# A change to a kernel

A Trainium2 kernel in raw Bass. Each change is traced through the code before it is run; then its result is given, and at the end why.

## The inputs

From the reference program:

~~~python
kernel_name = 'mk_prb_d1_jaxref_r8_7a434a'
_drawn_inputs = setup_inputs
def setup_inputs(seed: int=0):
    np.random.seed(seed)
    _w = jnp.asarray
    def _L0_attn_setup():
        import jax, jax.numpy as jnp
        import numpy as np
        B, N, D = (8, 128, 512)
        H = 8
        HEAD_DIM = D // H
        E = HEAD_DIM // H
        key = jax.random.key(seed)
        ks = jax.random.split(key, 7)
        s = 0.02
        return {'x': jax.random.normal(ks[0], (B, N, D), dtype=jnp.float32), 'Wqk_w': jax.random.normal(ks[1], (2 * HEAD_DIM, D), dtype=jnp.float32) * s, 'Wqk_b': jnp.zeros((2 * HEAD_DIM,), dtype=jnp.float32), 'Wv_w': jax.random.normal(ks[2], (HEAD_DIM, D), dtype=jnp.float32) * s, 'Wv_b': jnp.zeros((HEAD_DIM,), dtype=jnp.float32), 'Wo_w': jax.random.normal(ks[3], (D, HEAD_DIM), dtype=jnp.float32) * s, 'Wo_b': jnp.zeros((D,), dtype=jnp.float32)}
    _L0_attn_in = _L0_attn_setup()
    def _L0_ffn_setup():
        import jax, jax.numpy as jnp
        import numpy as np
        TOP_K = 2
        key = jax.random.key(seed)
        k0, k1, k2 = jax.random.split(key, 3)
        B, S, D, H, E = (4, 256, 512, 512, 8)
        sc = 1.0 / np.sqrt(D).astype(np.float32)
        x = jax.random.normal(k0, (B, S, D), dtype=jnp.float32)
        W_gate = jax.random.normal(k1, (D, E), dtype=jnp.float32) * sc
        b_gate = jnp.zeros((E,), dtype=jnp.float32)
        W_e = jax.random.normal(k2, (E, D, H), dtype=jnp.float32) * sc
        b_e = jnp.zeros((E, H), dtype=jnp.float32)
        return {'x': x, 'W_gate': W_gate, 'b_gate': b_gate, 'W_e': W_e, 'b_e': b_e}
    _L0_ffn_in = _L0_ffn_setup()
    _d = {'L0_attn_x': _L0_attn_in['x'], 'L0_attn_Wqk_w': _L0_attn_in['Wqk_w'], 'L0_attn_Wqk_b': _L0_attn_in['Wqk_b'], 'L0_attn_Wv_w': _L0_attn_in['Wv_w'], 'L0_attn_Wv_b': _L0_attn_in['Wv_b'], 'L0_attn_Wo_w': _L0_attn_in['Wo_w'], 'L0_attn_Wo_b': _L0_attn_in['Wo_b'], 'L0_ffn_W_gate': _L0_ffn_in['W_gate'], 'L0_ffn_b_gate': _L0_ffn_in['b_gate'], 'L0_ffn_W_e': _L0_ffn_in['W_e'], 'L0_ffn_b_e': _L0_ffn_in['b_e']}
    _x0 = _d['L0_attn_x']
    _d['L0_attn_x'] = jax.random.normal(jax.random.fold_in(jax.random.key(seed), 1), (4, 512, 512), dtype=_x0.dtype)
    del _x0
    return _d
def setup_inputs(seed=0):
    import zlib
    import numpy as np
    out = dict(_drawn_inputs(seed))
    spreads = {'L0_attn_Wqk_b': (0.0, 0.8),
     'L0_attn_Wv_b': (0.0, 0.8),
     'L0_attn_Wo_b': (0.0, 0.1),
     'L0_ffn_b_gate': (0.0, 0.1),
     'L0_ffn_b_e': (0.0, 0.1)}
    factors = {'L0_attn_Wqk_w': 8.0, 'L0_attn_Wv_w': 8.0, 'L0_attn_Wo_w': 8.0}
    for name, (base, spread) in spreads.items():
        noise = np.random.default_rng([zlib.crc32(name.encode()), seed]).standard_normal(out[name].shape)
        drawn = base * np.exp(spread * noise) if base else spread * noise
        out[name] = jnp.asarray(drawn.astype(out[name].dtype))
    for name, factor in factors.items():
        out[name] = (out[name] * factor).astype(out[name].dtype)
    return out
~~~

## The kernel

This version passes the check below. Parts that the changes do not touch are left out, as marked.

~~~python
from contextlib import ExitStack
import concourse.bass as bass
from concourse import mybir
F32 = mybir.dt.float32
F32R = mybir.dt.float32r
BF16 = mybir.dt.bfloat16
F16 = mybir.dt.float16
I32 = mybir.dt.int32
U32 = mybir.dt.uint32
ALU = mybir.AluOpType
ACT = mybir.ActivationFunctionType
AX = mybir.AxisListType
P = 128
B, N, D = 4, 512, 512
T = B * N
NT = T // P
KC = D // P
H, HE = 8, 8
HD = H * HE
G = 2
HG = H // G
NE, F = 8, 512
QT = N // P
NS = (2 * T + NE * (P - 1)) // P
NSE = NS + NS % 2
NC = 2 * NT
EPS = 1e-5
BY_128 = 1.5 * 2.0 ** 30
VC = HE + 1
V0 = 2 * HD
GC = V0 + H * VC
PW = GC + NE
RI = 6
RW = 5
RING = 3
GROUPS = ((0, 2), (2, 4), (4, 6), (6, 8), (8, 12), (12, 16))
RX = 14
XF = 12
LATE = 4
NW = 2 * LATE
SCALES_AT = {0: 4, 2: 5}
SPLIT_STEP = dict(zip((5, 7, 9, 11, 13, 15), range(NW - 2)))
W_STEP = {0: 0, 1: 1, 3: 2, 5: 3, 7: 4, 9: 5, 11: 6, 12: 7}
LATE_STEP = {13: (LATE,), 14: (LATE + 1,), 15: (LATE + 2, LATE + 3)}
TOPS_AT = {8: (0,), **{i: (2 * i - 17, 2 * i - 16) for i in range(9, NT)}}
AFTER = NE - 1
K_LAY, Q_LAY = (0, 1, 1, 1), (0, 2, 0, 2)
FREE_0, FREE_1 = NT, 2 * NT
SCORES_AT = 5, 21
FIRST_UNIT_AT = NS - 2
assert SCORES_AT[0] + H * QT // 2 <= SCORES_AT[1] and SCORES_AT[1] + H * QT // 2 <= FIRST_UNIT_AT
FIRST_HALF, HALVES = 2, 48
BY_ROWS = [(b, g) for b in range(B - 1) for g in range(G)]
def attention_and_experts(nc, x, wqk, bqk, wv, bv, wo, bo, wg, bg, we, be, out):
    x_rows = x.rearrange("b n d -> (b n) d")
    out_rows = out.rearrange("b n d -> (b n) d")
    xn_dram = nc.dram_tensor("xn_rows", (T, D), F32).ap()
    y_dram = nc.dram_tensor("expert_rows", (NS * P, F), F32).ap()
    ctx = ExitStack()
    with ctx:
        def sb(name, shape, dt, where=ctx):
            return where.enter_context(nc.sbuf_tensor(name, shape, dt))
        def sem(name):
            return ctx.enter_context(nc.semaphore(name))
# ... lines 65 to 67 left out
        before = sb("before", [P, P], BF16, const_era)
# ... lines 69 to 94 left out
        row_in = sb("row_in", [P, RI, D], F32, rows_era)
# ... lines 96 to 104 left out
        ecol = sb("ecol", [P, 4, NE], F32, rout)
# ... lines 106 to 153 left out
        ps_l = ctx.enter_context(nc.psum_tensor("ps_l", [P, 4, 512], F32))
        ps_r = ctx.enter_context(nc.psum_tensor("ps_r", [P, RING, 512], F32))
        ps_o = ctx.enter_context(nc.psum_tensor("ps_o", [P, 512], F32))
# ... lines 157 to 170 left out
        dve_step = sem("dve_step")
# ... lines 172 to 192 left out
        counted = sem("counted")
        experts_known = sem("experts_known")
        hot_ready = sem("hot_ready")
        pairs_ready = sem("pairs_ready")
# ... lines 197 to 228 left out
        def first_values(b):
            return v_first[:, b - 1] if b else v_first_0[:]
        def second_values(b):
            return v_second[:, QT * (b - 1):QT * b] if b else v_second_0[:]
        def unit_jobs(b, u):
            plan = {(0, 2): [("max", 1, 1)], (0, 3): [("k", 3, 0)], (0, 4): [("k", 3, 1)], (0, 5): [("q", 3, 0)], (0, 7): [("q", 3, 1)],
                    (1, 0): [("max", 2, 0)], (2, 0): [("max", 2, 1)], (2, 5): [("max", 3, 0)], (3, 2): [("max", 3, 1)]}.get((b, u), [])
            if b == B - 1:
                return plan + {2: [("o", b - 1, 0)], 3: [("turn", b - 1, 0)], 4: [("out", b - 1, 0), ("out", b - 1, 1)],
                               5: [("out", b - 1, 2)], 6: [("out", b - 1, 3), ("o", b, 0)]}.get(u, [])
            last = {2: [("o", b - 1, 0)], 3: [("turn", b - 1, 0)], 4: [("out", b - 1, 0)], 5: [("out", b - 1, 1)],
                    6: [("out", b - 1, 2)], 7: [("out", b - 1, 3)]}.get(u, [])
            return plan + (last if b >= 1 else [])
        def tile_jobs(n):
            return {14: [("max", 0, 0)], 18: [("k", 1, 0), ("k", 1, 1)],
                    20: [("q", 1, 0), ("q", 1, 1)], 22: [("max", 0, 1)], 30: [("max", 1, 0)], 32: [("k", 2, 0), ("k", 2, 1)],
                    34: [("q", 2, 0), ("q", 2, 1)], FIRST_UNIT_AT: [("first", 0, j) for j in range(HG)]}.get(n, [])
        def batch_scores(b, first, count):
            return [("score", b, HG * (a // (HG * QT)) + a % HG, a // HG % QT) for a in range(first, first + count)]
        def tile_scores(n):
            for b in range(2):
                k = n - SCORES_AT[b]
                if 0 <= k < H * QT // 2 and k % 2 == 0:
                    return batch_scores(b, 2 * k, HG)
            return []
        def tile_maxima(n):
            for b in range(2):
                k = n - SCORES_AT[b]
                if 0 <= k < H * QT // 2:
                    return batch_scores(b, 2 * k, 2)
            return []
        def spread_scores():
            halves = [[] for t in range(2 * 2 * HG * B)]
            left = [("score", b, g * HG + j, i) for b in range(2, B) for g in range(G) for i in range(QT) for j in range(HG)]
            for k in range(HALVES):
                t = FIRST_HALF + k
                for n in range(2 * H * QT * k // HALVES, 2 * H * QT * (k + 1) // HALVES):
                    taken = [item[2] % HG for item in halves[t]] + [2 * (t % 2), 2 * (t % 2) + 1]
                    item = [item for item in left if item[2] % HG not in taken][0]
                    left.remove(item)
                    halves[t].append(item)
            return halves
        half_scores = spread_scores()
        TAIL = ("o", 0), ("o", 1), ("turn", 0), ("out", 0), ("turn", 1), ("out", 1), ("out", 2), ("out", 3)
        LAST = 2 * HG * B - 1
# ... lines 274 to 286 left out
        KEPT = ("k", "q", "max", "turn", "first")
# ... lines 288 to 292 left out
        def ring_bank(item):
            return ps_r[:, in_bank[item], :] if in_bank[item] < RING else ps_o[:]
        def wait_kept(eng, item):
            if item[0] in KEPT:
                eng.wait_ge(freed_by_act, act_no[item] + 1)
            else:
                eng.wait_ge(freed_by_dve, dve_no[item] + 1)
        def wait_bank(eng, item):
            for other in user_before[item]:
                wait_kept(eng, other)
        def wait_moved(eng, b, g):
            eng.wait_ge(max_moved, 16 * 2 * QT * (G * b + g + 1))
        def wait_filled(eng, job):
            eng.wait_ge(misc_filled, misc_no[job] + 1)
        def wait_tail(eng, kind, part):
            eng.wait_ge(misc_filled, len(misc_no) + TAIL.index((kind, part)) + 1)
        def logit_pair(half):
            return (ps_t, ps_y)[half]
        def last_sums(part):
            return (ps_o[:], ps_r[:, RING - 1, :])[part]
        def tail_bank(i):
            return (ps_l[:, 2, :], ps_r[:, 2, :], ps_o[:], ps_l[:, 3, :])[i]
        def v_columns(ap):
            return ap[:, :, V0:GC].rearrange("p c (h e) -> p c h e", e=VC)
        ramp_ps, lower_ps = ps_t[:, 0, 0:NSE], ps_t[:, 0, NE * NE:2 * NE * NE].rearrange("p (e f) -> p e f", e=NE)
        pairs_ps, tokens_ps = ps_t[:, 0, P:2 * P], ps_t[:, 0, 3 * P + 2 * NC:3 * P + 3 * NC]
        ramp_pairs = pairs_ps.bitcast(F16).rearrange("p (c k) -> p c k", k=2)
        token_pairs = tokens_ps[:, 0:NC // 2].bitcast(F16).rearrange("p (j k) -> p j k", k=2)
        place = ps_t[:, 0, 2 * P:2 * P + NT * NE].rearrange("p (i e) -> p i e", e=NE)
        slot_f = ps_t[:, 0, 3 * P:3 * P + NC].rearrange("p (r i) -> p r i", r=2)
        assert NSE <= NE * NE and 2 * NE * NE <= P and NT * NE <= P and T <= 2 ** 11 and (NT - 2) % 2 == 0
        slot_t = ps_t[:, 0, 3 * P + NC:3 * P + 2 * NC].rearrange("p (r i) -> p r i", r=2)
        wp_ps = ps_r[:, 0:2, :].rearrange("p a (c n) -> p (a c) n", c=2)[:, :, 0:3 * HD]
        def x_buf(i):
            at = i % RX
            if at < RI:
                return row_in[:, at, :]
            return w_split[:, NE - 1, (at - RI) // KC, (at - RI) % KC, :].bitcast(F32)
        def x_landed(eng, i):
            eng.wait_ge(x_in[i % RX], 16 * (i // RX + 1))
        gate_ps = ps_y[:, 0, 0:KC * NE]
        gate_t = gate_ps.rearrange("p (e c) -> p c e", c=KC)
        wo_ps = ps_t[:, 1, :].rearrange("k (c p) -> k c p", c=KC)
        bias_ps = ps_y[:, 1, 0:PW]
        gate_raw = w_split[0:KC, NE - 2, 1, 0:2, :].bitcast(F32).rearrange("c a n -> c (a n)")
        bias_row = w_split[0:1, NE - 2, 1, 2, 0:PW].bitcast(F32)
        one_row = w_split[0:1, NE - 2, 1, 3, 0:P].bitcast(F32)
        def by_columns(w):
            return w[:].rearrange("k (p c) -> k c p", c=KC)
        def weight_buf(n):
            return w_split[:, NE - 2, 0, n, :].bitcast(F32)
        def norm_group(i):
            return [first <= i < end for first, end in GROUPS].index(True)
        def lay_out(eng, step, steps, b, which):
            s, first, hi_at, lo_at, laid = ((0, 0.0, (2, 10), 18, q_laid[b]) if which == "q" else
                                            (1, 1.0, (2, 18), 10, k_laid[b]))
            exact = proj[:, QT * b:QT * (b + 1), 0:2 * HD].rearrange("p i (h e s) -> p i h e s", e=HE, s=2)[:, :, :, :, s]
            heads = lay[(Q_LAY if which == "q" else K_LAY)[b]][:].rearrange("p i (h c) -> p i h c", c=32)
            for at in hi_at:
                eng.tensor_copy(heads[:, :, :, at:at + HE].bitcast(F32R), exact).then_inc(step, 1)
            eng.memset(heads[:, :, :, 0:2], first).then_inc(step, 1)
            steps[0] += 3
            eng.wait_ge(step, steps[0])
            eng.tensor_tensor(heads[:, :, :, lo_at:lo_at + HE], exact, heads[:, :, :, hi_at[0]:hi_at[0] + HE],
                              ALU.subtract).then_inc(laid, 1)
        block = ctx.enter_context(nc.Block())
        @block.sync
        def _(sp):
            def load_x(i):
                if i >= RX:
                    sp.wait_ge(xn_made, i - RX + 1)
                sp.dma_start(x_buf(i), x_rows[i * P:(i + 1) * P, :]).then_inc(x_in[i % RX], 16)
            def load_w(c):
                if c >= RW:
                    sp.wait_ge(w_hi_made, c - RW + 1)
                e, half = divmod(c, 2)
                src = we[e].rearrange("(c p) h -> p c h", p=P)[:, 2 * half:2 * half + 2, :]
                sp.dma_start(w_split[:, e, 1, 2 * half:2 * half + 2, :].bitcast(F32), src).then_inc(w_in[c % RW], 16)
            def load_late(e):
                if e == NE - 1:
                    sp.wait_ge(xn_made, RX)
                sp.dma_start(w_split[:, e, 1, :, :].bitcast(F32), we[e].rearrange("(c p) h -> p c h", p=P)).then_inc(late_in[e - LATE], 16)
            for i in range(XF):
                load_x(i)
            for i in range(NT):
                sp.wait_ge(xn_made, i + 1)
                sp.dma_start(xn_dram[i * P:(i + 1) * P, :], row_mid[:, i % 4, :]).then_inc(xn_out[i % 4], 16)
                if i + XF < NT:
                    load_x(i + XF)
                if i in W_STEP:
                    load_w(W_STEP[i])
                for e in LATE_STEP.get(i, ()):
                    load_late(e)
            def load_bias_e(k):
                es = slice(NE // 2 * k, NE // 2 * (k + 1))
                sp.dma_start(bias_e[:, es, :], be[es, :].rearrange("(a e) h -> a e h", a=1).to_broadcast([P, NE // 2, F])).then_inc(bias_e_in[k], 16)
            sp.wait_ge(projected, NT)
            sp.wait_ge(proj_kept, NT)
            load_bias_e(0)
            sp.wait_ge(rows_turned, 2)
            load_bias_e(1)
            def move_max(b, g):
                if (b, g) != (0, 0):
                    sp.wait_ge(max_moved, 16 * 2 * QT * (G * b + g))
                wait_kept(sp, ("max", b, g))
                for s in range(2):
                    for i in range(QT):
                        rows = slice((s * QT + i) * HG, (s * QT + i + 1) * HG)
                        sp.dma_start(q_t[b][s:P:32, g, i * P:(i + 1) * P].bitcast(F32), max_rows[rows, g, :].bitcast(F32)).then_inc(max_moved, 16)
            MOVES_AT = {15: (0, 0), 23: (0, 1), 31: (1, 0)}
            for n in range(NS):
                sp.wait_ge(y_done, n + 1)
                sp.dma_start(y_dram[n * P:(n + 1) * P, :], row_mid[:, n % 4, :]).then_inc(y_out[n % 4], 16)
                if n in MOVES_AT:
                    move_max(*MOVES_AT[n])
            def load_acc(i):
                sp.dma_start(acc[:, i, :], x_rows[i * P:(i + 1) * P, :]).then_inc(acc_in[i], 16)
            def store(i):
                if i < NT - QT:
                    wait_kept(sp, ("out", i // QT, i % QT))
                elif i < NT - 1:
                    sp.wait_ge(res_made, i - (NT - QT) + 1)
                else:
                    sp.wait_ge(last_made, 1)
                sp.dma_start(out_rows[i * P:(i + 1) * P, :], res[:, i % 4, :]).then_inc(res_out[i % 4], 16)
            sp.wait_ge(y_made, NS)
            for i in range(QT):
                load_acc(i)
            move_max(1, 1)
            for i in range(QT, NT):
                load_acc(i)
            move_max(2, 0)
            for i in range(NT):
                if i == QT:
                    move_max(2, 1)
                store(i)
            for s in range(4):
                sp.wait_ge(res_out[s], 16 * NT // 4)
        @block.gpsimd
        def _(pool):
            steps = [0]
            def link(ins):
                steps[0] += 1
                ins.then_inc(pool_step, 1)
                pool.wait_ge(pool_step, steps[0])
            link(pool.memset(ident[:], 0.0))
            pool.affine_select(out=ident[:], in_=ident[:], compare_op=ALU.not_equal, fill=1.0, base=0,
                               pattern=[[-1, P]], channel_multiplier=1).then_inc(consts_ready, 1)
            pool.memset(eps_t[:], EPS).then_inc(consts_ready, 1)
            link(pool.memset(ones[:], 1.0))
            pool.affine_select(out=before[:], in_=ones[:], compare_op=ALU.is_gt, fill=0.0, base=0,
                               pattern=[[1, P]], channel_multiplier=-1).then_inc(consts_ready, 1)
            link(pool.iota(ramp_i[:], pattern=[[1, P]], base=0, channel_multiplier=0))
            pool.tensor_copy(ramp[:], ramp_i[:]).then_inc(consts_ready, 1)
            pool.iota(token_i[:], pattern=[[0, 2], [P, NT]], base=0, channel_multiplier=1).then_inc(consts_ready, 1)
            link(pool.memset(lower[:], 1.0))
            pool.affine_select(out=lower[:], in_=lower[:], compare_op=ALU.is_gt, fill=0.0, base=0,
                               pattern=[[1, NE], [-1, NE]], channel_multiplier=0).then_inc(consts_ready, 1)
            def root(g):
                ts = slice(*GROUPS[g])
                pool.wait_ge(var_ready, g + 1)
                link(pool.tensor_scalar(small[:, 0, ts], mv[:, ts, 1], EPS, None, ALU.add))
                pool.tensor_tensor(small[:, 2, ts], small[:, 0, ts], small[:, 4, ts], ALU.pow).then_inc(root_ready, 1)
            def pool_scales(g):
                ts = slice(*GROUPS[g])
                mean, d, r, a, s = mv[:, ts, 0], small[:, 0, ts], small[:, 2, ts], small[:, 1, ts], small[:, 3, ts]
                pool.wait_ge(var_ready, g + 1)
                link(pool.tensor_scalar(d, mv[:, ts, 1], EPS, None, ALU.add))
                link(pool.tensor_tensor(r, d, small[:, 4, ts], ALU.pow))
                link(pool.tensor_tensor(a, r, d, ALU.mult))
                link(pool.tensor_tensor(d, a, r, ALU.mult))
                link(pool.tensor_scalar(a, d, 0.5, -1.5, ALU.mult, ALU.add))
                link(pool.tensor_tensor(s, a, r, ALU.mult))
                pool.tensor_tensor(small[:, 6, ts], mean, s, ALU.mult).then_inc(norm_ready, 1)
                pool.tensor_scalar(small[:, 5, ts], s, -1.0, None, ALU.mult).then_inc(norm_ready, 1)
            def low_half(c):
                e, half = divmod(c, 2)
                pool.wait_ge(w_in[c % RW], 16 * (c // RW + 1))
                pool.wait_ge(w_hi_made, c + 1)
                cs = slice(2 * half, 2 * half + 2)
                pool.tensor_tensor(w_split[:, e, 1, cs, :], w_split[:, e, 1, cs, :].bitcast(F32), w_split[:, e, 0, cs, :].bitcast(F32),
                                   ALU.subtract).then_inc(w_lo_made, 1)
            for w in (wp_hi, wp_lo):
                pool.memset(v_columns(w[:])[:, :, :, HE].bitcast(F32), 0.0).then_inc(sums_ready, 1)
            pool.memset(bias_row[:, V0:GC].rearrange("p (h e) -> p h e", e=VC)[:, :, HE], float(HD) ** 0.5).then_inc(sums_ready, 1)
            pool.memset(one_row, 1.0).then_inc(sums_ready, 1)
            link(pool.memset(small[:, 4, :], -0.5))
            root(0)
            root(1)
            pool_scales(2)
            pool_scales(3)
            pool.wait_ge(wo_in, 16)
            pool.tensor_copy(weight_buf(2).rearrange("p (c r k) -> p c r k", c=KC, r=2),
                             weight_buf(3)[:, 0:KC * HD].rearrange("p (c k) -> p c k", c=KC).unsqueeze(2).to_broadcast([P, KC, 2, HD])).then_inc(wo_doubled, 1)
            pool.wait_ge(consts_ready, 6)
            pool.tensor_copy(ramp_2[:], ramp[:].unsqueeze(2).to_broadcast([P, P, 2])).then_inc(pairs_ready, 1)
            pool.tensor_copy(token_2[:], token_i[:]).then_inc(pairs_ready, 1)
            for c in range(NW - 2):
                if c in SCALES_AT:
                    pool_scales(SCALES_AT[c])
                low_half(c)
            pool.wait_ge(projected, NT)
            pool.wait_ge(proj_kept, NT)
            pool.wait_ge(ramp_ready, 4)
            link(pool.memset(lay_0[:], 0.0))
            lay_out(pool, pool_step, steps, 0, "k")
            low_half(NW - 2)
            wait_filled(pool, ("k", 0, 1))
            lay_out(pool, pool_step, steps, 0, "q")
            for s in range(4):
                pool.wait_ge(xn_out[s], 16 * NT // 4)
            pool.wait_ge(xn_made, NT)
            pool.wait_ge(gather_ready, 1)
            def gather(n):
                if n >= RI:
                    pool.wait_ge(rows_turned, n - RI + 1)
                pool.indirect_dma_start(row_in[:, n % RI, :], None, xn_dram,
                                        bass.IndirectOffsetOnAxis(ap=gather_i[:, n:n + 1], axis=0)).then_inc(rows_in[n % RI], 16)
            for n in range(RI):
                if n == 3:
                    low_half(NW - 1)
                    pool.wait_ge(experts_known, 1)
                gather(n)
            pool.wait_ge(half_bias, 1)
            def widen(b):
                tiles = slice(QT * b, QT * (b + 1))
                heads = proj[:, tiles, V0:GC].rearrange("p i (g j e) -> p i g j e", g=G, e=VC)
                pool.tensor_copy(first_values(b)[:, :, 0:VC], heads[:, 0, 0]).then_inc(values_wide, 1)
                pool.tensor_copy(second_values(b)[:, :, :, VC:2 * VC], heads[:, :, 1]).then_inc(values_wide, 1)
            for n in range(NS):
                if n == 10:
                    pool.memset(v_first_0[:, :, VC:2 * VC], 0.0).then_inc(values_wide, 1)
                    pool.memset(v_second_0[:, :, :, 0:VC], 0.0).then_inc(values_wide, 1)
                    widen(0)
                pool.wait_ge(y_relu, n + 1)
                pool.tensor_tensor(row_mid[:, n % 4, :], row_mid[:, n % 4, :], bias_o[:], ALU.add).then_inc(y_done, 1)
                if n + RI < NS:
                    gather(n + RI)
                if n == FREE_0 - 1:
                    pool.wait_ge(y_made, FREE_0)
                    link(pool.memset(lay_1[:], 0.0))
                    lay_out(pool, pool_step, steps, 1, "k")
                if n == FREE_0:
                    link(pool.memset(lay_2[:], 0.0))
                    lay_out(pool, pool_step, steps, 1, "q")
                if n == 23:
                    wait_filled(pool, ("k", 1, 1))
                    lay_out(pool, pool_step, steps, 2, "k")
                if n == 26:
                    wait_filled(pool, ("q", 0, 1))
                    lay_out(pool, pool_step, steps, 2, "q")
                if n == 36:
                    wait_filled(pool, ("k", 2, 1))
                    lay_out(pool, pool_step, steps, 3, "k")
            wait_filled(pool, ("q", 1, 1))
            lay_out(pool, pool_step, steps, 3, "q")
            pool.wait_ge(y_made, NS)
            pool.memset(v_first[:, :, :, VC:2 * VC], 0.0).then_inc(values_wide, 1)
            pool.memset(v_second[:, :, :, 0:VC], 0.0).then_inc(values_wide, 1)
            widen(1)
            for s in range(4):
                pool.wait_ge(y_out[s], 16 * ((NS - s + 3) // 4))
            def add_rows(i, r):
                if r == 0:
                    pool.wait_ge(acc_in[i], 16)
                else:
                    pool.wait_ge(y_added[i], 16)
                pool.indirect_dma_start(acc[:, i, :], None, y_dram,
                                        bass.IndirectOffsetOnAxis(ap=slots_i[:, r, i:i + 1], axis=0),
                                        compute_op=ALU.add).then_inc(y_added[i], 16)
            for i in range(NT + 2):
                if i == 6:
                    widen(2)
                if i < NT:
                    add_rows(i, 0)
                if i >= 2:
                    add_rows(i - 2, 1)
        @block.scalar
        def _(act):
            def row(ap):
                return ap.rearrange("(a d) -> a d", a=1).to_broadcast([P, ap.shape[0]])
            act.dma_start(weight_buf(0), wqk).then_inc(weights_in, 16)
            act.dma_start(weight_buf(1)[0:HD], wv).then_inc(weights_in, 16)
            act.dma_start(gate_raw, wg.rearrange("(c p) e -> c (p e)", p=P)).then_inc(gate_in, 16)
            act.wait_ge(consts_ready, 2)
            act.activation(small[:, 7, 0:1], eps_t[:], ACT.Exp)
            def one(ap):
                return ap.rearrange("(a d) -> a d", a=1)
            act.dma_start(bias_row[:, 0:2 * HD], one(bqk)).then_inc(biases_in, 16)
            act.dma_start(bias_row[:, V0:GC].rearrange("p (h e) -> p h e", e=VC)[:, :, 0:HE], one(bv).rearrange("a (h e) -> a h e", e=HE)).then_inc(biases_in, 16)
            act.dma_start(bias_row[:, GC:PW], one(bg)).then_inc(biases_in, 16)
            act.dma_start(weight_buf(3)[:, 0:KC * HD], wo.rearrange("(p c) k -> p (c k)", c=KC)).then_inc(wo_in, 16)
            def split_w(c):
                e, half = divmod(c, 2)
                if c < NW:
                    act.wait_ge(w_in[c % RW], 16 * (c // RW + 1))
                else:
                    act.wait_ge(late_in[e - LATE], 16)
                act.activation(w_split[:, e, 0, 2 * half:2 * half + 2, :], w_split[:, e, 1, 2 * half:2 * half + 2, :].bitcast(F32),
                               ACT.Copy).then_inc(w_hi_made, 1)
            def hi(i):
                act.wait_ge(turned, i + 1)
                if i >= 2:
                    act.wait_ge(projected, i - 1)
                act.activation(t_hi[:, i % 2, :], ps_t[:, i % 2, :], ACT.Copy).then_inc(hi_made, 1)
            def projection_halves():
                act.wait_ge(weights_turned, 1)
                act.activation(wp_hi[:, :, 0:V0], wp_ps[:, :, 0:V0], ACT.Copy).then_inc(weights_split, 1)
                act.activation(v_columns(wp_hi[:])[:, :, :, 0:HE], wp_ps[:, :, V0:3 * HD].rearrange("p c (h e) -> p c h e", e=HE),
                               ACT.Copy).then_inc(weights_split, 1)
            for i in range(NT):
                act.wait_ge(norm_ready, 2 * (norm_group(i) + 1))
                x_landed(act, i)
                if i >= 4:
                    act.wait_ge(turned, i - 3)
                    act.wait_ge(xn_out[i % 4], 16 * (i // 4))
                act.activation(row_mid[:, i % 4, :], x_buf(i), ACT.Identity,
                               bias=small[:, 6, i:i + 1], scale=small[:, 5, i:i + 1]).then_inc(xn_made, 1)
                if i == 0:
                    projection_halves()
                if i == 1:
                    act.wait_ge(gate_turned, 1)
                    act.activation(wp_hi[:, :, GC:PW], gate_t, ACT.Copy).then_inc(weights_split, 1)
                if i >= 1:
                    hi(i - 1)
                if i == 1:
                    act.wait_ge(bias_spread, 1)
                    act.activation(bias_p[:], bias_ps, ACT.Copy).then_inc(bias_kept, 1)
                if i == 2:
                    act.dma_start(bias_o[:], row(bo)).then_inc(bias_o_in, 16)
                if i in SPLIT_STEP:
                    split_w(SPLIT_STEP[i])
            hi(NT - 1)
            act.wait_ge(consts_ready, 6)
            act.wait_ge(lo_made, NT - 1)
            act.wait_ge(pairs_ready, 2)
            act.activation(ramp_ps, ramp[:, 0:NSE], ACT.Copy).then_inc(ramp_ready, 1)
            act.activation(pairs_ps, ramp_2[:].rearrange("p c k -> p (c k)").bitcast(F32), ACT.Copy).then_inc(ramp_ready, 1)
            act.activation(tokens_ps[:, 0:NC // 2], token_2[:].rearrange("p r i -> p (r i)").bitcast(F32), ACT.Copy).then_inc(ramp_ready, 1)
            act.activation(lower_ps, lower[:], ACT.Copy).then_inc(ramp_ready, 1)
            for c in range(NW - 2, NW):
                split_w(c)
            act.wait_ge(bias_o_in, 16)
            act.activation(bias_o[:], bias_o[:], ACT.Copy, scale=0.5).then_inc(half_bias, 1)
            act.wait_ge(wo_turned, 1)
            act.activation(by_columns(wo_hi), wo_ps, ACT.Copy).then_inc(wo_split, 1)
            for c in range(NW, NW + 4):
                split_w(c)
            def rows_high(n):
                act.wait_ge(rows_turned, n + 1)
                if n >= 2:
                    act.wait_ge(y_made, n - 1)
                act.activation(t_hi[:, n % 2, :], ps_t[:, n % 2, :], ACT.Copy).then_inc(rows_hi, 1)
            def relu(n):
                act.wait_ge(y_biased, n + 1)
                act.activation(row_mid[:, n % 4, :], row_mid[:, n % 4, :], ACT.Relu, scale=0.5).then_inc(y_relu, 1)
            def keep(kind, b, g):
                job = (kind, b, g)
                wait_filled(act, job)
                if kind == "first":
                    act.wait_ge(y_made, FREE_1)
                    act.activation(probs[:, 0, g, :], ring_bank(job), ACT.Exp).then_inc(freed_by_act, 1)
                    return
                if kind == "k":
                    if b == 2:
                        act.wait_ge(y_made, FREE_1)
                    dst = k_t[b][:, g, :]
                elif kind == "q" or kind == "max" and (b, g) not in BY_ROWS:
                    dst = q_t[b][:, g, :]
                elif kind == "max":
                    if b >= 1:
                        wait_moved(act, b - 1, g)
                    act.activation(max_rows[:, g, :], ring_bank(job)[0:2 * QT * HG, 0:P], ACT.Copy).then_inc(freed_by_act, 1)
                    return
                else:
                    if b >= 1:
                        wait_filled(act, ("out", b - 1, QT - 1))
                    dst = o_t[:]
                act.activation(dst, ring_bank(job), ACT.Copy).then_inc(freed_by_act, 1)
            def exponentials(n, half):
                act.wait_ge(logits_ready, 2 * n + half - 1)
                if n == 1:
                    act.wait_ge(y_made, NS)
                if half == 0 and n >= 2:
                    act.wait_ge(pv_done, n - 1)
                for cs in query_halves if (n, half) == (LAST, 1) else [slice(0, N)]:
                    act.activation(probs[:, n % 2, 2 * half:2 * half + 2, cs], logit_pair(half)[:, :, cs], ACT.Exp).then_inc(exp_done, 1)
            for job in ring[0:4]:
                keep(*job)
            for n in range(NS + 1):
                if n < NS:
                    rows_high(n)
                if n in (1, 2):
                    for c in range(NW + 2 + 2 * n, NW + 4 + 2 * n):
                        split_w(c)
                if n == NS:
                    exponentials(1, 0)
                if n == FIRST_UNIT_AT + 1:
                    for job in tile_jobs(n - 1):
                        keep(*job)
                if n >= 1:
                    relu(n - 1)
                    for job in tile_jobs(n - 1) if n != FIRST_UNIT_AT + 1 else ():
                        keep(*job)
            def keep_o(units):
                act.wait_ge(pv_done, units)
                b = (units - 1) // (2 * HG)
                if b >= 1:
                    wait_filled(act, ("o", b - 1, 0))
                act.activation(o_sum[:, 0, :], ps_o[:], ACT.Copy).then_inc(o_kept, 1)
            for b in range(B):
                for u in range(2 * HG):
                    n = 2 * HG * b + u
                    for half in range(2):
                        if 2 * n + half > 2:
                            exponentials(n, half)
                        if half == 0:
                            for job in unit_jobs(b, u):
                                if job[0] in KEPT:
                                    keep(*job)
                    if (u == 0 and b >= 1) or (b, u) == (B - 1, HG):
                        keep_o(n)
# ... lines 715 to 725 left out
        def _(dve):
            steps = [0]
            def link(ins):
                steps[0] += 1
                ins.then_inc(dve_step, 1)
                dve.wait_ge(dve_step, steps[0])
            def moments(i):
                x_landed(dve, i)
                link(dve.bn_stats(stats[:, i % 4, :], x_buf(i)))
                dve.bn_aggr(mv[:, i, :], stats[:, i % 4, :]).then_inc(dve_step, 1)
                steps[0] += 1
            def variance(g):
                ts = slice(*GROUPS[g])
                dve.wait_ge(dve_step, steps[0])
                dve.tensor_scalar(ps_o[:, ts], mv[:, ts, 1], EPS, None, ALU.add).then_inc(var_ready, 1)
            ENDS = {end - 1 for first, end in GROUPS[2:]}
            def later_moments(i):
                x_landed(dve, i)
                link(dve.bn_stats(stats[:, i % 4, :], x_buf(i)))
                dve.bn_aggr(mv[:, i, :], stats[:, i % 4, :]).then_inc(var_ready if i in ENDS else dve_step, 1)
                steps[0] += i not in ENDS
            def scales(g):
                ts = slice(*GROUPS[g])
                r, mean = small[:, 2, ts], mv[:, ts, 0]
                d, a, c, s = (ps_o[:, k * NT:(k + 1) * NT][:, ts] for k in range(4))
                dve.wait_ge(var_ready, g + 1)
                dve.wait_ge(root_ready, g + 1)
                link(dve.scalar_tensor_tensor(out=a, in0=r, scalar=-0.5, in1=d, op0=ALU.mult, op1=ALU.mult))
                link(dve.scalar_tensor_tensor(out=c, in0=r, scalar=1.0, in1=a, op0=ALU.mult, op1=ALU.mult))
                link(dve.scalar_tensor_tensor(out=s, in0=c, scalar=1.5, in1=r, op0=ALU.add, op1=ALU.mult))
                dve.scalar_tensor_tensor(out=small[:, 6, ts], in0=mean, scalar=-1.0, in1=s,
                                         op0=ALU.mult, op1=ALU.mult).then_inc(norm_ready, 1)
                dve.tensor_copy(small[:, 5, ts], s).then_inc(norm_ready, 1)
            def low(i):
                dve.wait_ge(hi_made, i + 1)
                if i >= 2:
                    dve.wait_ge(projected, i - 1)
                dve.tensor_tensor(t_lo[:, i % 2, :], ps_t[:, i % 2, :], t_hi[:, i % 2, :].bitcast(F32),
                                  ALU.subtract).then_inc(lo_made, 1)
            def keep_proj(i):
                dve.wait_ge(projected, i + 1)
                if i == 0:
                    dve.wait_ge(bias_kept, 1)
                dve.tensor_tensor(proj[:, i, :], ps_y[:, i % 2, 0:PW], bias_p[:], ALU.add).then_inc(proj_kept, 1)
            def top(i):
                dve.wait_ge(proj_kept, i + 1)
                logits = proj[:, i, GC:PW]
                link(dve.max(top_v[:, i, :], logits))
                dve.max_index(top_i[:, i, :], top_v[:, i, :], logits).then_inc(dve_step, 1)
                steps[0] += 1
# ... lines 776 to 803 left out
            def choose(first, end, chosen):
                ts = slice(first, end)
                dve.wait_ge(dve_step, steps[0])
                link(dve.tensor_copy(top_f[:, :, ts], top_i[:, ts, 0:2].rearrange("p i r -> p r i")))
                link(dve.tensor_tensor(pick[:, :, ts], ramp[:, 0:NE].unsqueeze(1).unsqueeze(1).to_broadcast([P, 2, end - first, NE]),
                                       top_f[:, :, ts].unsqueeze(3).to_broadcast([P, 2, end - first, NE]), ALU.is_equal))
                dve.tensor_reduce(chosen, pick[:, :, ts].rearrange("p r i e -> p i e r"), AX.X, ALU.max).then_inc(mask_ready, 1)
# ... lines 811 to 848 left out
            link(dve.tensor_reduce(te_f[:], te_cmp[:], AX.X, ALU.add))
            dve.tensor_scalar(expert_i[:], te_f[:], float(NE - 1), None, ALU.min).then_inc(experts_known, 1)
            def late_low(c):
                e, half = divmod(c, 2)
                dve.wait_ge(late_in[e - LATE], 16)
                dve.wait_ge(w_hi_made, c + 1)
                cs = slice(2 * half, 2 * half + 2)
                dve.tensor_tensor(w_split[:, e, 1, cs, :], w_split[:, e, 1, cs, :].bitcast(F32), w_split[:, e, 0, cs, :].bitcast(F32),
                                  ALU.subtract).then_inc(w_lo_made, 1)
            dve.wait_ge(wo_split, 1)
            dve.tensor_tensor(by_columns(wo_lo), wo_ps, by_columns(wo_hi).bitcast(F32), ALU.subtract).then_inc(wo_split, 1)
            def rows_low(n):
                dve.wait_ge(rows_hi, n + 1)
                dve.tensor_tensor(t_lo[:, n % 2, :], ps_t[:, n % 2, :], t_hi[:, n % 2, :].bitcast(F32),
                                  ALU.subtract).then_inc(rows_lo, 1)
            for c in range(NW, NW + 2):
                late_low(c)
            dve.wait_ge(experts_known, 1)
            def maximum(item):
                kind, b, h, i = item
                dve.wait_ge(scores_ready, score_no[item] + 1)
                if b >= 2 and item == group_scores[b, 0][0]:
                    dve.wait_ge(max_laid, 2 * (b - 1))
                dve.tensor_reduce(row_max[:, b % 2, h, i:i + 1], ring_bank(item), AX.X, ALU.max).then_inc(freed_by_dve, 1)
# ... lines 873 to 907 left out
            def lay_sums(bank, ts):
                count = ts.stop - ts.start
                sums = bank.rearrange("p (i j c) -> p i j c", j=HG, c=32)[:, ts, :, 0:G * VC].rearrange("p i j (g e) -> p i j g e", g=G)
                exact = o_exact[:, ts].rearrange("p i (g j e) -> p i g j e", g=G, e=HE)
                link(dve.reciprocal(o_inv[:, ts], sums[:, :, :, :, HE]))
                link(dve.tensor_tensor(exact[:, :, 0], sums[:, :, :, 0, 0:HE],
                                       o_inv[:, ts, :, 0].unsqueeze(3).to_broadcast([P, count, HG, HE]), ALU.mult))
                return dve.tensor_tensor(exact[:, :, 1], sums[:, :, :, 1, 0:HE],
                                         o_inv[:, ts, :, 1].unsqueeze(3).to_broadcast([P, count, HG, HE]), ALU.mult)
            def lay_both(b):
                job = ("o", b, 0)
                wait_filled(dve, job)
                if b >= 1:
                    wait_filled(dve, ("turn", b - 1, 0))
                lay_sums(ring_bank(job), slice(0, QT)).then_inc(freed_by_dve, 1)
                wait_kept(dve, job)
                link(dve.tensor_copy(o_tok[:, :, 0:HD].bitcast(F32R), o_exact[:]))
                dve.tensor_tensor(o_tok[:, :, HD:2 * HD], o_exact[:], o_tok[:, :, 0:HD], ALU.subtract).then_inc(o_laid, 1)
# ... lines 926 to 939 left out
            def result(b, i):
                n = QT * b + i
                job = ("out", b, i)
                dve.wait_ge(y_added[n], 32)
                if n >= 4:
                    dve.wait_ge(res_out[n % 4], 16 * (n // 4))
                wait_filled(dve, job)
                dve.tensor_tensor(res[:, n % 4, :], ring_bank(job), acc[:, n, :], ALU.add).then_inc(freed_by_dve, 1)
            def serve(jobs):
                for kind, b, g in jobs:
                    if kind == "o":
                        if b < B - 1:
                            lay_both(b)
                        else:
                            lay_o(b, g)
                    elif kind == "out":
                        result(b, g)
# ... lines 957 to 965 left out
            def lay_half(piece):
                wait_tail(dve, "o", piece)
                tiles = range(QT // 2 * piece, QT // 2 * (piece + 1))
                ts = slice(tiles[0], tiles[-1] + 1)
                cs = slice(HG * HE, 2 * HG * HE)
                sums = ps_r[:, piece, :].rearrange("p (i j c) -> p i j c", j=HG, c=32)
                exact = o_exact[:, :, cs].rearrange("p i (j e) -> p i j e", e=HE)
                link(dve.reciprocal(o_inv[:, ts, :, 0], sums[:, ts, :, HE]))
                link(dve.tensor_tensor(exact[:, ts], sums[:, ts, :, 0:HE], o_inv[:, ts, :, 0].unsqueeze(3).to_broadcast([P, QT // 2, HG, HE]), ALU.mult))
                link(dve.tensor_copy(o_tok[:, ts, cs].bitcast(F32R), o_exact[:, ts, cs]))
                dve.tensor_tensor(o_tok[:, ts, HD + HG * HE:HD + 2 * HG * HE], o_exact[:, ts, cs], o_tok[:, ts, cs],
                                  ALU.subtract).then_inc(o_laid, 1)
# ... lines 978 to 986 left out
        def _(pe):
            def unread_ones(count):
                for _ in range(count):
                    pe.matmul(ps_r[:, 2, :], ones[:], ones[:].unsqueeze(1).to_broadcast([P, KC, P]), start=True, stop=True)
# ... lines 991 to 1005 left out
            def turn(i):
                pe.wait_ge(xn_made, i + 1)
                if i >= 2:
                    pe.wait_ge(lo_made, i - 1)
                for c in range(KC):
                    mm = pe.transpose(ps_t[:, i % 2, c * P:(c + 1) * P], row_mid[:, i % 4, c * P:(c + 1) * P], ident[:])
                mm.then_inc(turned, 1)
# ... lines 1013 to 1065 left out
            def scores(item):
                kind, b, h, i = item
                g, rows = h // HG, slice(32 * (h % HG), 32 * (h % HG) + 32)
                if item == group_scores[b, g][0]:
                    wait_kept(pe, ("k", b, g))
                    wait_kept(pe, ("q", b, g))
                wait_bank(pe, item)
                pe.matmul(ring_bank(item), q_t[b][rows, g, i * P:(i + 1) * P], k_t[b][rows, g, :], start=True, stop=True).then_inc(scores_ready, 1)
            def first_logits(job):
                rows = slice(32 * job[2], 32 * job[2] + 32)
                wait_moved(pe, 0, 0)
                wait_bank(pe, job)
                pe.matmul(ring_bank(job), k_t[0][rows, 0, 0:P], q_t[0][rows, 0, :], start=True, stop=True).then_inc(misc_filled, 1)
# ... lines 1079 to 1128 left out
            def last_rows(part):
                pe.wait_ge(y_added[NT - 1], 32)
                pe.wait_ge(exp_done, 2 * LAST - 1)
                cs = query_halves[part]
                pe.matmul(tail_bank(QT - 1)[:, cs], ident[:], acc[:, NT - 1, cs], start=(part == 0), stop=False)
            def unread(count, columns=D, bank=ps_r[:, 2, :]):
                for _ in range(count):
                    pe.matmul(bank[:, 0:columns], ones[:], ones[:].unsqueeze(1).to_broadcast([P, columns // P, P]), start=True, stop=True)
# ... lines 1137 to 1168 left out
            def turn_rows(n):
                pe.wait_ge(rows_in[n % RI], 16 * (n // RI + 1))
                if n >= 2:
                    pe.wait_ge(rows_lo, n - 1)
                elif n == 1:
                    pe.wait_ge(wo_split, 2)
                for c in range(KC):
                    mm = pe.transpose(ps_t[:, n % 2, c * P:(c + 1) * P], row_in[:, n % RI, c * P:(c + 1) * P], ident[:])
                mm.then_inc(rows_turned, 1)
            pe.wait_ge(experts_known, 1)
            turn_rows(0)
            for n in range(NS):
# ... lines 1181 to 1252 left out
_INS = ['L0_attn_x', 'L0_attn_Wqk_w', 'L0_attn_Wqk_b', 'L0_attn_Wv_w', 'L0_attn_Wv_b', 'L0_attn_Wo_w', 'L0_attn_Wo_b',
        'L0_ffn_W_gate', 'L0_ffn_b_gate', 'L0_ffn_W_e', 'L0_ffn_b_e']
_OUTS = [((B, N, D), 'float32')]
def kernel(**inputs):
# ... lines 1257 to 1262 left out
    for name in _INS:
        a = _np.ascontiguousarray(inputs[name])
        arrays[f"in_{name}_dram"] = a
        args.append(nc.dram_tensor(f"in_{name}_dram", a.shape, _mybir.dt.from_np(a.dtype), kind="ExternalInput").ap())
    for i, (shape, dtype) in enumerate(_OUTS):
        dt = _mybir.dt.from_np(_np.dtype(dtype))
        args.append(nc.dram_tensor(f"out_{i}_dram", shape, dt, kind="ExternalOutput").ap())
# ... lines 1270 to 1273 left out
~~~

## The check

Each version is built for the chip and then run in the instruction-level simulator with its race detector on. The run must end, and the outputs must be finite and agree with the reference within bounds. A version can fail by a data race, a semaphore race, a deadlock, NaN or inf, wrong values, a read of memory that it has not written, or a refusal by the build. The simulator fills memory that was never written with NaN and refuses most reads of bytes that still belong to an earlier tile.

## Change 1, to the kernel above

~~~diff
--- before.py
+++ after.py
@@ -509,7 +509,7 @@
                 pool.indirect_dma_start(row_in[:, n % RI, :], None, xn_dram,
                                         bass.IndirectOffsetOnAxis(ap=gather_i[:, n:n + 1], axis=0)).then_inc(rows_in[n % RI], 16)
             for n in range(RI):
-                if n == 3:
+                if n == 4:
                     low_half(NW - 1)
                     pool.wait_ge(experts_known, 1)
                 gather(n)
~~~

### Trace

1. One hunk, in the Pool program's first gather loop, `for n in range(RI)` with `RI = 6`. The test `if n == 3:` becomes `if n == 4:`, so `low_half(NW - 1)` and `pool.wait_ge(experts_known, 1)` run between gathers 3 and 4 instead of between 2 and 3. Touched: gather 3's destination `row_in[:, 3, :]`, its index `gather_i[:, 3:4]`, its source `xn_dram`, `rows_in[3]`, and the issue time of `low_half(7)` on `w_split[:, 3, 1, 2:4, :]` with `w_lo_made`.

2. New Pool order: gather(0), gather(1), gather(2), gather(3), low_half(7), wait `experts_known >= 1`, gather(4), gather(5). Old order: three gathers, the pair, three gathers. No instruction is added or lost; exactly one DMA crosses one subtraction and one wait.

3. Are gather 3's inputs complete without `experts_known`? The source rows are covered by `pool.wait_ge(xn_out[s], 16 * NT // 4)`, 64 on each of four semaphores. Four stores of 16 each give 64, the full total, so all 16 row tiles have landed. The indices are covered by `pool.wait_ge(gather_ready, 1)`, which gathers 0 to 2 also rely on for their columns of the same tensor. The DVE write of `gather_i` is in omitted lines (811 to 848), so whether one increment covers column 3 is unprinted; the single threshold before the loop, with a tensor named whole, does not separate columns 0-2 from 3.

4. Is the destination free? `x_buf(i)` uses `row_in[:, i % 14, :]` for remainders below 6. Slot 3 held x tile 3 alone; tiles 14 and 15 take slots 0 and 1. Its ScalarE reader increments `xn_made`, and Pool has waited `xn_made >= NT`. Its DVE reader, `bn_stats`, precedes the `norm_ready` count on which that ScalarE read waits. Slot 3 is therefore as drained as slot 2 before the loop begins.

5. Could routing scratch share slot 3's bytes? The wait on `experts_known` follows the final DVE use of `te_cmp` and `te_f`, so this deserves suspicion. `row_in` is declared in `rows_era`, `ecol` in `rout`. Lines 96 to 104 and 106 to 153 are left out, so the placement of `te_cmp` and any closing of an era are not shown. Every printed use of `row_in` is an x load, a statistic, a normalisation, a gather or a transpose. No printed line puts DVE scratch in it; the question stays a residual risk.

6. Readers of gather 3: `turn_rows(3)` waits `rows_in[3] >= 16 * (3 // 6 + 1)` = 16. The gather increments that semaphore by 16, and the next user, gather(9), first waits `rows_turned >= 4`, after transpose 3 has finished. The Trainium skill's DMA page says the full 16 means that all the data has landed, and that is the threshold used. Each slot has its own semaphore, so no different DMA can meet this count.

7. Does delaying `low_half(7)` disturb anything? c = 7 gives e = 3, half = 1; it waits `w_in[2] >= 32` and `w_hi_made >= 8`. ScalarE's `split_w(7)` runs after `ramp_ready` work and waits only `w_in`, not a gather. The subtraction reads and writes `w_split[:, 3, 1, 2:4]`, while gather 3 writes `row_in`; x buffers in `w_split` belong to expert 7. DVE's `late_low` also increments `w_lo_made`, already unordered with this Pool instruction in the printed code; the total is unchanged.

8. Can a cycle form? gather(3) has no slot wait because 3 < RI. `experts_known` comes from DVE, whose printed tail before it needs no gather. PE waits `experts_known` itself before `turn_rows(0)`, so the later pipeline, including first-tile writes at Pool n = 10, still follows it through `y_relu`. gather(4) and gather(5) keep the old guard. All operands retain their shapes, so legality is unchanged.

9. Riskiest access: the gather write to `row_in[:, 3, :]` while DVE still forms the expert table. Against the printed x uses it is closed by `pool.wait_ge(xn_made, NT)`, and its index read by `gather_ready`. Deadlock and semaphore faults are closed by steps 6 to 8. A hidden overlap with routing scratch would give a data race, but no printed line establishes one. The forecast is a pass, with that overlap as the main doubt.

Verdict before the run: it passes the check (chance of passing: 60 in 100).

### Result

The version failed with a data race.

~~~text
RaceCondition: Single-core race (core 0)
WRITE(row_in) without proper synchronization with prior op READ(ecol) which is DVE instruction #139, but this WRITE is only synchronized with DVE instructions through #138. The current op is SDMA packets on SWDGE queue 0 (qPoolDynamic) engines 0,1,2,3,4,5,6,7,8,9,10,11,12,13,14,15 (#3 on engine 0).
Prior Instruction I-1780 : DVE TensorScalarPtr out=[dt.float32@ecol_set+16:[[32, 128], [1, 8]]] in=[dt.float32@ecol_set+8:[[32, 128], [1, 8]], -1610612736, dt.float32@ecol_set:[[32, 128], [1, 8]]] op0=AluOpType.add reverse0=False op1=AluOpType.add reverse1=False apply_transpose=False is_tensor_scalar_addr=False is_scalar_tensor_tensor=True is_tensor_tensor_scan=False negate_second_output=False  update:S[dve_step]++1
Current Instruction I-464 :  PL DMACopy out=[dt.float32@row_in_set+1536:[[3072, 128], [1, 512]]] in=[dt.float32@xn_rows_set:[[512, 2048], [1, 512]], dt.int32@gather_i_set+3:[[39, 128], [1, 1]], R[Pool_last_index_462]] queue=qPoolDynamic mode=Copy oob_is_err=True cce_op=AluOpType.bypass single_packet=False ant_dge_precooked=False  update:S[rows_in3]+=16
~~~

## Trying a fix

The message sets gather 3's write, at `row_in_set+1536` = 3 * 512, against DVE instruction #139, which reads `ecol` at +8 and +0. The write is ordered only behind DVE #138. So slot 3 shares bytes with routing scratch, the overlap that step 5 left open. `gather_ready` likely covers only the work through #138. DVE increments `experts_known` later, after `te_f`. Moving `if n == 3:` to `if n == 4:` carried `pool.wait_ge(experts_known, 1)` past gather 3, so its DMA may overwrite `ecol` before #139 reads it. A repair must order that read before the gather. The wait alone returns to n = 3. `low_half(NW - 1)` stays at n = 4, as the change intended. A new semaphore at the last `ecol` read would need a left-out line.

~~~diff
--- before.py
+++ after.py
@@ -510,7 +510,8 @@
                                         bass.IndirectOffsetOnAxis(ap=gather_i[:, n:n + 1], axis=0)).then_inc(rows_in[n % RI], 16)
             for n in range(RI):
+                if n == 3:
+                    pool.wait_ge(experts_known, 1)
                 if n == 4:
                     low_half(NW - 1)
-                    pool.wait_ge(experts_known, 1)
                 gather(n)
             pool.wait_ge(half_bias, 1)
~~~

Gathers 3, 4 and 5 all follow `experts_known` again, as in the passing kernel, so the `ecol` read precedes slot 3's write. The new order puts `low_half(7)` after that wait and after gather 3. A cycle would need DVE to await this subtraction before `experts_known`, and no printed line does so. `w_lo_made` keeps its total, but its increment moves relative to `late_low`; those two were already unordered. A pass is very likely. Chance of passing: 93 in 100.

The patched version passed the check.

The run confirms that gather 3 is clean once `experts_known` stands before it, and that `low_half(7)` may follow that wait and the gather; the patched version was not run on a chip. The patch cures the fault by the order that the passing kernel had. It gives up gather 3's issue ahead of `experts_known`, and keeps it ahead of `low_half(7)`. The try's reading of what `gather_ready` covers, and of the last `ecol` read as earlier than `experts_known`, rests on left-out lines.

## Why change 1 failed

The deciding rule comes from the message and the code: a buffer whose bytes had other users under another name must wait for its old readers and writers, not only for its own inputs. Before the change, `pool.wait_ge(experts_known, 1)` at `n == 3` gave that order, although no gather reads the expert table. A chip is exposed too: the Trainium skill's architecture page calls unsynchronised access to the same memory by independent engines a real hazard. Whether the DMA would land before the read was not run.

The trace in hindsight. Step 5 asked the right question and named both eras, `rows_era` for `row_in` and `rout` for `ecol`. It did not settle it: it looked for the overlap only among uses printed under the name `row_in`, and left the rest as a residual risk.

The moved line was itself the evidence. Pool uses `experts_known` nowhere else in the printed code, the gathers read only `gather_i` and `xn_dram`, and PE takes its own `experts_known` wait before `turn_rows(0)`. A wait that Pool needs for no data, placed exactly before `gather(3)`, pointed to a guard on the destination's bytes. The placement of the buffers is not printed, so from the code alone the overlap could only be inferred.

Step 4's "as drained as slot 2" counted only users under the name `row_in` and is false. Step 9 named the access that raced and the kind of fault, but still forecast a pass. Step 2 undercounts: `low_half(7)` holds two waits of its own, on `w_in` and `w_hi_made`, so gather 3 crossed three waits. The patched version still lets it cross those two and passes, so only the `experts_known` one mattered. The slot, semaphore and `low_half(7)` counts in steps 6 and 7 hold.

To carry over. When a change moves a wait past a DMA into a buffer declared in one of several scoped eras, ask what the wait protects; if the DMA needs no data from it, suspect old readers or writers of the same bytes under another name.
